# Embedding gathers, two field-interaction layers with pooling, and a three-layer network

A Trainium2 kernel in raw Bass, and a series of changes to it. Each change is traced through the code, then its result is given.

For each batch of 128 rows, `pool` gathers 39 embedding fields into `emb`, copies on the vector queue lay them out as four groups of four dimensions in `x0`, and `pool` multiplies field pairs one tile (one embedding dimension) at a time. The tensor queue transposes the pairs, forms the first interaction layer in `x1_bank`, and multiplies it by a high and low split of W2 into a ring of five `y_bank` banks. The scalar queue scales six bank groups of a tile and the vector queue accumulates the other four; vector folds then reduce the tile into `p2_part`, or for a batch's last tile into `p2_all`. A `Fori` loop runs all batches but the last, which is written out after it, and the pooled results and the dense features then pass through the top layers. Only counting semaphores order the queues, three of which start with credits: `act_scaled` with 3, `dve_read` with 2 and `folded` with 2.

## The inputs

The reference program's inputs, by name, type and shape:

~~~text
dense_ctx: float32 [1024, 16]
ids: int32 [1024, 39]
tbl_0: float32 [12500, 16]
tbl_1: float32 [125000, 16]
tbl_2: float32 [1250, 16]
tbl_3: float32 [125000, 16]
tbl_4: float32 [12500, 16]
tbl_5: float32 [125000, 16]
tbl_6: float32 [125000, 16]
tbl_7: float32 [1000, 16]
tbl_8: float32 [1250, 16]
tbl_9: float32 [12500, 16]
tbl_10: float32 [12500, 16]
tbl_11: float32 [1000, 16]
tbl_12: float32 [1000, 16]
tbl_13: float32 [125000, 16]
tbl_14: float32 [125000, 16]
tbl_15: float32 [125000, 16]
tbl_16: float32 [1000, 16]
tbl_17: float32 [125000, 16]
tbl_18: float32 [1250, 16]
tbl_19: float32 [1000, 16]
tbl_20: float32 [125000, 16]
tbl_21: float32 [1000, 16]
tbl_22: float32 [1250, 16]
tbl_23: float32 [12500, 16]
tbl_24: float32 [125000, 16]
tbl_25: float32 [125000, 16]
tbl_26: float32 [1250, 16]
tbl_27: float32 [1000, 16]
tbl_28: float32 [1250, 16]
tbl_29: float32 [12500, 16]
tbl_30: float32 [125000, 16]
tbl_31: float32 [1250, 16]
tbl_32: float32 [125000, 16]
tbl_33: float32 [1000, 16]
tbl_34: float32 [125000, 16]
tbl_35: float32 [1000, 16]
tbl_36: float32 [1000, 16]
tbl_37: float32 [12500, 16]
tbl_38: float32 [12500, 16]
W_top1: float32 [272, 512]
b_top1: float32 [512]
W_top2: float32 [512, 256]
b_top2: float32 [256]
W_top3: float32 [256, 1]
L0_rec_W1: float32 [128, 39, 39]
L0_rec_b1: float32 [128]
L0_rec_W2: float32 [128, 128, 39]
L0_rec_b2: float32 [128]
~~~

## The kernel

This version passes the check below.

~~~python
from contextlib import ExitStack
import concourse.bass as bass
from concourse import mybir
F32 = mybir.dt.float32
F32R = mybir.dt.float32r
U32 = mybir.dt.uint32
ALU = mybir.AluOpType
ACT = mybir.ActivationFunctionType
AX_X = mybir.AxisListType.X
P = 128
D = 16
BANK = 512
MB = BANK // P
RING = 5
ACT_CREDIT = 3
DVE_CREDIT = 2
FOLD_CREDIT = 2
PREP = 4
def build(nc, dense_ctx, ids, tables, W_top1, b_top1, W_top2, b_top2, W_top3, W1, b1, W2, b2, eye, out):
    B, DC = dense_ctx.shape
    S, M, _ = W1.shape
    NB = B // P
    SHIFTS = (M + 1) // 2
    PAIRS = SHIFTS * M
    CH = 7
    CK = (PAIRS + CH - 1) // CH
    EXT = M + SHIFTS - 1
    NG = (M + MB - 1) // MB
    H1, H2 = W_top1.shape[1], W_top2.shape[1]
    act_banks = [q for q in range(NG) if q % RING % 2 == 0]
    dve_banks = [q for q in range(NG) if q % RING % 2 == 1]
    NA, NV = len(act_banks), len(dve_banks)
    assert (S, NG, NA, NV, D) == (P, 2 * RING, 6, 4, 16)
    def fields(q):
        return range(MB * q, min(MB * q + MB, M))
    with ExitStack() as ctx:
        def sb(name, shape, dt=F32):
            return ctx.enter_context(nc.sbuf_tensor(name, shape, dt))
        def sem(name):
            return ctx.enter_context(nc.semaphore(name))
        y_bank = ctx.enter_context(nc.psum_tensor("y_bank", [P, RING, BANK], F32))
        turn_bank = ctx.enter_context(nc.psum_tensor("turn_bank", [P, 2, BANK], F32))
        x1_bank = ctx.enter_context(nc.psum_tensor("x1_bank", [P, BANK], F32))
        ident = sb("ident", [P, P])
        idx = sb("idx", [P, M], U32)
        emb = sb("emb", [P, M * D])
        x0 = sb("x0", [P, D // 4, 4, EXT])
        pairs = sb("pairs", [P, 2, CH * CK])
        pairs_t = sb("pairs_t", [P, 2, CH, 2 * P])
        w1_ext = sb("w1_ext", [P, EXT, EXT])
        w1_fold = sb("w1_fold", [P, CH * CK])
        w1_t = sb("w1_t", [P, CH, S])
        w2_raw = sb("w2_raw", [P, P, M])
        w2_high = sb("w2_high", [P, M * S], F32R)
        w2_low = sb("w2_low", [P, M * S], F32R)
        b1_col = sb("b1_col", [P, 1])
        b2_row = sb("b2_row", [P, S])
        x1_full = sb("x1_full", [P, D, P])
        x1_high = sb("x1_high", [P, 2, 2 * P], F32R)
        x1_low = sb("x1_low", [P, 2, 2 * P], F32R)
        scaled = sb("scaled", [P, 2, NA, BANK])
        pool_sum = sb("pool_sum", [P, 2, BANK])
        mac = sb("mac", [P, 2, 2 * S])
        fold4 = sb("fold4", [P, BANK])
        fold2 = sb("fold2", [P, 2 * S])
        fold1 = sb("fold1", [P, S])
        p2_part = sb("p2_part", [P, S])
        p1_all = sb("p1_all", [P, B])
        p2_all = sb("p2_all", [P, NB * S])
        p2_t = sb("p2_t", [P, B])
        dense = sb("dense", [P, NB, DC])
        dense_t = sb("dense_t", [P, B])
        wt1 = sb("wt1", [P, 3, H1])
        wt2 = sb("wt2", [P, H1 // P, H2])
        wt3 = sb("wt3", [P, H2 // P])
        bt1 = sb("bt1", [P, H1 // P])
        bt2 = sb("bt2", [P, H2 // P])
        h1 = sb("h1", [P, H1 // P, BANK])
        h2 = sb("h2", [P, H2 // P, BANK])
        y_row = sb("y_row", [1, B])
        ids_in = sem("ids_in")
        ident_in = sem("ident_in")
        w1_in = sem("w1_in")
        w2_in = sem("w2_in")
        small_in = sem("small_in")
        gathered = sem("gathered")
        w1_step = sem("w1_step")
        w1_turned = sem("w1_turned")
        w1_copied = sem("w1_copied")
        w2_turned = sem("w2_turned")
        w2_rounded = sem("w2_rounded")
        w2_split = sem("w2_split")
        dense_turned = sem("dense_turned")
        dense_copied = sem("dense_copied")
        staged = sem("staged")
        paired = sem("paired")
        turned = sem("turned")
        evacuated = sem("evacuated")
        l1_done = sem("l1_done")
        x1_rounded = sem("x1_rounded")
        x1_split = sem("x1_split")
        y_for_act = sem("y_for_act")
        y_for_dve = sem("y_for_dve")
        act_scaled = sem("act_scaled")
        mac_done = sem("mac_done")
        dve_read = sem("dve_read")
        pool_added = sem("pool_added")
        fold_step = sem("fold_step")
        folded = sem("folded")
        p1_reduced = sem("p1_reduced")
        p2_turned = sem("p2_turned")
        p2_copied = sem("p2_copied")
        top_sum = sem("top_sum")
        top_act = sem("top_act")
        y_out = sem("y_out")
        block = ctx.enter_context(nc.Block())
        @block.sync
        def _(sp):
            sp.dma_start(idx[:, :], ids[0:P, :]).then_inc(ids_in, 16)
            sp.dma_start(w1_ext[:, 0:M, 0:M], W1).then_inc(w1_in, 16)
            sp.dma_start(ident[:, :], eye).then_inc(ident_in, 16)
            sp.dma_start(w2_raw[:, :, :], W2).then_inc(w2_in, 16)
            small = [
                (b1_col[:, :], b1.rearrange("(s o) -> s o", o=1)),
                (b2_row[:, :], b2.rearrange("(o s) -> o s", o=1).to_broadcast([P, S])),
                (dense[:, :, :], dense_ctx.rearrange("(t p) c -> p t c", p=P)),
                (wt1[:, 0:2, :], W_top1[0:2 * P, :].rearrange("(c p) n -> p c n", p=P)),
                (wt1[0:DC, 2, :], W_top1[2 * P:2 * P + DC, :]),
                (wt2[:, :, :], W_top2.rearrange("(c p) n -> p c n", p=P)),
                (wt3[:, :], W_top3.rearrange("(c p) o -> p (c o)", p=P)),
                (bt1[:, :], b_top1.rearrange("(c p) -> p c", p=P)),
                (bt2[:, :], b_top2.rearrange("(c p) -> p c", p=P)),
            ]
            with nc.allow_non_contiguous_dma(reason="a few hundred bias and W_top3 elements"):
                for dst, src in small:
                    sp.dma_start(dst, src).then_inc(small_in, 16)
            with sp.Fori(0, NB - 1, 1) as i:
                sp.wait_ge(gathered, i * (16 * M) + 16 * M)
                sp.dma_start(idx[:, :], ids[bass.ds(i * P + P, P), :]).then_inc(ids_in, 16)
            sp.wait_ge(top_act, 2 * (H1 // P + H2 // P + 1))
            sp.dma_start(out.rearrange("b o -> o b"), y_row[:, :]).then_inc(y_out, 16)
            sp.wait_ge(y_out, 16)
        SMALL = 16 * 9
        @block.gpsimd
        def _(pool):
            def gather(f):
                pool.indirect_dma_start(emb[:, f * D:(f + 1) * D], None, tables[f],
                                        bass.IndirectOffsetOnAxis(ap=idx[:, f:f + 1], axis=0)).then_inc(gathered, 16)
            def products(i, t):
                i, t = (i + 1, t - D) if t >= D else (i, t)
                g, dd = t // 4, t % 4
                pool.wait_ge(staged, i * 8 + (2 * g + 2))
                if not (isinstance(i, int) and i == 0 and t < 2):
                    pool.wait_ge(turned, i * (2 * D) + (2 * t - 2))
                base = x0[:, g, dd, 0:M]
                near = base.unsqueeze(1).to_broadcast([P, SHIFTS, M])
                far = bass.AP(base.tensor, base.offset, [list(base.ap[0]), [1, SHIFTS], [1, M]])
                dst = pairs[:, t % 2, 0:PAIRS].rearrange("p (k h) -> p k h", h=M)
                pool.tensor_tensor(dst, near, far, ALU.mult).then_inc(paired, 1)
            def add_first(i, t):
                pool.wait_ge(act_scaled, i * (NA * D) + (NA * t + 2 + ACT_CREDIT))
                pool.wait_ge(folded, i * D + (t - 1 + FOLD_CREDIT))
                pool.tensor_tensor(pool_sum[:, t % 2, :], scaled[:, t % 2, 0, :], scaled[:, t % 2, 1, :],
                                   ALU.add).then_inc(pool_added, 1)
            FIRST, LAST = 1, 9
            share = [M * n // (LAST - FIRST + 1) for n in range(LAST - FIRST + 2)]
            def body(i, last=False):
                for t in range(D):
                    if not last and t == FIRST:
                        pool.wait_ge(staged, i * 8 + 8)
                        pool.wait_ge(ids_in, i * 16 + 32)
                    if not (last and t + PREP >= D):
                        products(i, t + PREP)
                    if not last and FIRST <= t <= LAST:
                        for f in range(share[t - FIRST], share[t - FIRST + 1]):
                            gather(f)
                    add_first(i, t)
            pool.wait_ge(ids_in, 16)
            for f in range(M):
                gather(f)
            pool.wait_ge(w1_step, 1)
            for t in range(PREP):
                products(0, t)
            with pool.Fori(0, NB - 1, 1) as i:
                body(i)
            body(NB - 1, last=True)
        @block.tensor
        def _(pe):
            def turn(i, t, half):
                i, t = (i + 1, t - D) if t >= D else (i, t)
                if half == 0:
                    pe.wait_ge(paired, i * D + (t + 1))
                if not (isinstance(i, int) and i == 0 and t == 0):
                    pe.wait_ge(evacuated, i * (2 * D) + (2 * t - 1 + half))
                chunks = range(0, 4) if half == 0 else range(4, CH)
                for n, c in enumerate(chunks):
                    mm = pe.transpose(turn_bank[0:CK, half, n * P:(n + 1) * P],
                                      pairs[:, t % 2, c * CK:(c + 1) * CK], ident[:, :])
                mm.then_inc(turned, 1)
            def layer1(i, pair, c):
                i, pair = (i + 1, pair - D // 2) if pair >= D // 2 else (i, pair)
                if c == 0:
                    pe.wait_ge(evacuated, i * (2 * D) + (4 * pair + 4))
                    if not (isinstance(i, int) and i == 0 and pair == 0):
                        pe.wait_ge(x1_rounded, i * (D // 2) + pair)
                mm = pe.matmul(x1_bank[:, 0:2 * P], w1_t[0:CK, c, :], pairs_t[0:CK, pair % 2, c, :],
                               start=(c == 0), stop=(c == CH - 1))
                if c == CH - 1:
                    mm.then_inc(l1_done, 1)
            def layer2(i, t, q):
                bank, n = q % RING, S * len(fields(q))
                if q == 0 and t % 2 == 0:
                    pe.wait_ge(x1_split, i * (D // 2) + (t // 2 + 1))
                if q in act_banks:
                    pe.wait_ge(act_scaled, i * (NA * D) + (NA * t + act_banks.index(q) + 1))
                else:
                    pe.wait_ge(dve_read, i * (NV * D) + (NV * t + dve_banks.index(q) + 1))
                cols = slice(MB * S * q, MB * S * q + n)
                high = x1_high[:, t // 2 % 2, t % 2 * P:(t % 2 + 1) * P]
                low = x1_low[:, t // 2 % 2, t % 2 * P:(t % 2 + 1) * P]
                dst = y_bank[:, bank, 0:n]
                pe.matmul(dst, low, w2_high[:, cols], start=True, stop=False)
                pe.matmul(dst, high, w2_low[:, cols], start=False, stop=False)
                mm = pe.matmul(dst, high, w2_high[:, cols], start=False, stop=True)
                mm.then_inc(y_for_act if q in act_banks else y_for_dve, 1)
            BEHIND = [
                {0: ("l1", 0), 1: ("turn", 0), 2: ("l1", 1), 4: ("l1", 2), 5: ("turn", 1), 7: ("l1", 3)},
                {0: ("l1", 4), 1: ("l1", 5), 2: ("l1", 6), 5: ("turn", 0), 7: ("turn", 1)},
            ]
            def body(i, last=False):
                for t in range(D):
                    for q in range(NG):
                        layer2(i, t, q)
                        what, n = BEHIND[t % 2].get(q, (None, 0))
                        if what == "l1" and not (last and t // 2 + 1 >= D // 2):
                            layer1(i, t // 2 + 1, n)
                        if what == "turn" and not (last and t + PREP >= D):
                            turn(i, t + PREP, n)
            pe.wait_ge(ident_in, 16)
            pe.wait_ge(w2_in, 16)
            for q in range(NG):
                if q >= RING:
                    pe.wait_ge(w2_split, q - RING + 1)
                for n, m in enumerate(fields(q)):
                    mm = pe.transpose(y_bank[:, q % RING, n * P:(n + 1) * P], w2_raw[:, :, m], ident[:, :])
                mm.then_inc(w2_turned, 1)
            pe.wait_ge(w1_step, 6)
            for c in range(CH):
                mm = pe.transpose(turn_bank[0:CK, c // 4, c % 4 * P:(c % 4 + 1) * P],
                                  w1_fold[:, c * CK:(c + 1) * CK], ident[:, :])
            mm.then_inc(w1_turned, 1)
            pe.wait_ge(small_in, SMALL)
            for half in range(2):
                if half:
                    pe.wait_ge(dense_copied, 1)
                for n in range(NB // 2):
                    mm = pe.transpose(x1_bank[0:DC, n * P:(n + 1) * P], dense[:, half * NB // 2 + n, :], ident[:, :])
                mm.then_inc(dense_turned, 1)
            pe.wait_ge(w1_copied, 1)
            for t in range(PREP):
                turn(0, t, 0)
                turn(0, t, 1)
            pe.wait_ge(dense_copied, 2)
            for c in range(CH):
                layer1(0, 0, c)
            pe.wait_ge(w2_split, NG)
            with pe.Fori(0, NB - 1, 1) as i:
                body(i)
            body(NB - 1, last=True)
            pe.wait_ge(folded, NB * D + FOLD_CREDIT)
            for half in range(2):
                for n in range(NB // 2):
                    b = half * NB // 2 + n
                    mm = pe.transpose(turn_bank[:, half, n * P:(n + 1) * P], p2_all[:, b * S:(b + 1) * S], ident[:, :])
                mm.then_inc(p2_turned, 1)
            pe.wait_ge(p1_reduced, NB)
            pe.wait_ge(act_scaled, NB * NA * D + ACT_CREDIT)
            step = 0
            for half in range(2):
                rows = slice(half * BANK, (half + 1) * BANK)
                pe.wait_ge(p2_copied, half + 1)
                for c in range(H1 // P):
                    if step >= RING:
                        pe.wait_ge(top_act, step - RING + 1)
                    dst = y_bank[:, step % RING, :]
                    cols = slice(c * P, (c + 1) * P)
                    pe.matmul(dst, wt1[:, 0, cols], p1_all[:, rows], start=True, stop=False)
                    pe.matmul(dst, wt1[0:DC, 2, cols], dense_t[0:DC, rows], start=False, stop=False)
                    pe.matmul(dst, wt1[:, 1, cols], p2_t[:, rows], start=False, stop=True).then_inc(top_sum, 1)
                    step += 1
                pe.wait_ge(top_act, step)
                for c in range(H2 // P):
                    for k in range(H1 // P):
                        mm = pe.matmul(y_bank[:, step % RING, :], wt2[:, k, c * P:(c + 1) * P], h1[:, k, :],
                                       start=(k == 0), stop=(k == H1 // P - 1))
                    mm.then_inc(top_sum, 1)
                    step += 1
                pe.wait_ge(top_act, step)
                for k in range(H2 // P):
                    mm = pe.matmul(y_bank[0:1, step % RING, :], wt3[:, k:k + 1], h2[:, k, :],
                                   start=(k == 0), stop=(k == H2 // P - 1))
                mm.then_inc(top_sum, 1)
                step += 1
        @block.scalar
        def _(act):
            def scale(i, t, a):
                q = act_banks[a]
                if a == 0:
                    act.wait_ge(folded, i * D + (t - 1 + FOLD_CREDIT))
                act.wait_ge(y_for_act, i * (NA * D) + (NA * t + a + 1))
                for n, m in enumerate(fields(q)):
                    ins = act.activation(scaled[:, t % 2, a, n * S:(n + 1) * S], y_bank[:, q % RING, n * S:(n + 1) * S],
                                         ACT.Copy, scale=x0[:, t // 4, t % 4, m:m + 1])
                ins.then_inc(act_scaled, 1)
            def evacuate(i, t, half):
                i, t = (i + 1, t - D) if t >= D else (i, t)
                act.wait_ge(turned, i * (2 * D) + (2 * t + half + 1))
                if t % 2 == 0 and half == 0 and not (isinstance(i, int) and i == 0 and t < 4):
                    act.wait_ge(l1_done, i * (D // 2) + (t // 2 - 1))
                c0, c1 = (0, 4) if half == 0 else (4, CH)
                act.activation(pairs_t[0:CK, t // 2 % 2, c0:c1, t % 2 * P:(t % 2 + 1) * P],
                               turn_bank[0:CK, half, 0:(c1 - c0) * P].rearrange("p (c n) -> p c n", n=P),
                               ACT.Copy).then_inc(evacuated, 1)
            def first_maps(i, pair):
                i, pair = (i + 1, pair - D // 2) if pair >= D // 2 else (i, pair)
                act.wait_ge(l1_done, i * (D // 2) + (pair + 1))
                if pair == 0 and not (isinstance(i, int) and i == 0):
                    act.wait_ge(p1_reduced, i)
                act.activation(x1_full[:, 2 * pair:2 * pair + 2, :],
                               x1_bank[:, 0:2 * P].rearrange("p (d n) -> p d n", n=P),
                               ACT.Relu, bias=b1_col[:, 0:1])
                act.activation(x1_high[:, pair % 2, :], x1_bank[:, 0:2 * P],
                               ACT.Relu, bias=b1_col[:, 0:1]).then_inc(x1_rounded, 1)
            BEHIND = [
                {1: ("evacuate", 0), 3: ("evacuate", 1)},
                {1: ("maps", 0), 3: ("evacuate", 0), 4: ("evacuate", 1)},
            ]
            def body(i, last=False):
                for t in range(D):
                    for a in range(NA):
                        scale(i, t, a)
                        what, n = BEHIND[t % 2].get(a, (None, 0))
                        if what == "maps" and not (last and t // 2 + 1 >= D // 2):
                            first_maps(i, t // 2 + 1)
                        if what == "evacuate" and not (last and t + PREP >= D):
                            evacuate(i, t + PREP, n)
            act.sem_inc(act_scaled, ACT_CREDIT)
            for q in range(NG):
                act.wait_ge(w2_turned, q + 1)
                n = S * len(fields(q))
                act.activation(w2_high[:, MB * S * q:MB * S * q + n], y_bank[:, q % RING, 0:n],
                               ACT.Copy).then_inc(w2_rounded, 1)
            act.wait_ge(w1_turned, 1)
            act.activation(w1_t[0:CK, 0:4, :], turn_bank[0:CK, 0, :].rearrange("p (c n) -> p c n", n=P), ACT.Copy)
            act.activation(w1_t[0:CK, 4:CH, :], turn_bank[0:CK, 1, 0:(CH - 4) * P].rearrange("p (c n) -> p c n", n=P),
                           ACT.Copy).then_inc(w1_copied, 1)
            act.wait_ge(small_in, SMALL)
            for half in range(2):
                act.wait_ge(dense_turned, half + 1)
                act.activation(dense_t[0:DC, half * BANK:(half + 1) * BANK], x1_bank[0:DC, :],
                               ACT.Copy).then_inc(dense_copied, 1)
            for t in range(PREP):
                evacuate(0, t, 0)
                evacuate(0, t, 1)
            first_maps(0, 0)
            with act.Fori(0, NB - 1, 1) as i:
                body(i)
            body(NB - 1, last=True)
            for half in range(2):
                act.wait_ge(p2_turned, half + 1)
                act.activation(p2_t[:, half * BANK:(half + 1) * BANK], turn_bank[:, half, :],
                               ACT.Copy).then_inc(p2_copied, 1)
            step = 0
            for half in range(2):
                for c in range(H1 // P):
                    act.wait_ge(top_sum, step + 1)
                    act.activation(h1[:, c, :], y_bank[:, step % RING, :], ACT.Relu,
                                   bias=bt1[:, c:c + 1]).then_inc(top_act, 1)
                    step += 1
                for c in range(H2 // P):
                    act.wait_ge(top_sum, step + 1)
                    act.activation(h2[:, c, :], y_bank[:, step % RING, :], ACT.Relu,
                                   bias=bt2[:, c:c + 1]).then_inc(top_act, 1)
                    step += 1
                act.wait_ge(top_sum, step + 1)
                act.activation(y_row[:, half * BANK:(half + 1) * BANK], y_bank[0:1, step % RING, :],
                               ACT.Copy).then_inc(top_act, 1)
                step += 1
        @block.vector
        def _(dve):
            def macs(i, t, v, part):
                i, t = (i + 1, t - D) if t >= D else (i, t)
                q = dve_banks[v]
                if part == 0:
                    dve.wait_ge(y_for_dve, i * (NV * D) + (NV * t + v + 1))
                for n in (2 * part, 2 * part + 1):
                    m = MB * q + n
                    src = y_bank[:, q % RING, n * S:(n + 1) * S]
                    dst = mac[:, t % 2, n % 2 * S:(n % 2 + 1) * S]
                    x = x0[:, t // 4, t % 4, m:m + 1]
                    if v == 0 and n == 1:
                        ins = dve.tensor_scalar(dst, src, x, None, ALU.mult)
                    else:
                        if n == 1:
                            dve.wait_ge(dve_read, i * (NV * D) + (NV * t + v + DVE_CREDIT))
                        elif v or n:
                            dve.wait_ge(mac_done, i * (3 * NV * D) + (3 * NV * t + 3 * v + max(n - 1, 0)))
                        first = b2_row[:, :] if v == 0 and n == 0 else dst
                        ins = dve.scalar_tensor_tensor(out=dst, in0=src, scalar=x, in1=first,
                                                       op0=ALU.mult, op1=ALU.add)
                    if n < 3:
                        ins.then_inc(mac_done, 1)
                    else:
                        ins.then_inc(dve_read, 1)
            def fold(i, t, step):
                mine = scaled[:, t % 2]
                done = NA * t + ACT_CREDIT
                if step:
                    dve.wait_ge(fold_step, i * (7 * D) + (7 * t + step))
                if step == 0:
                    dve.wait_ge(act_scaled, i * (NA * D) + (done + 4))
                    dve.tensor_tensor(fold4[:, :], mine[:, 2, :], mine[:, 3, :], ALU.add).then_inc(fold_step, 1)
                elif step == 1:
                    dve.wait_ge(act_scaled, i * (NA * D) + (done + 5))
                    dve.tensor_tensor(fold4[:, :], fold4[:, :], mine[:, 4, :], ALU.add).then_inc(fold_step, 1)
                elif step == 2:
                    n = S * len(fields(NG - 1))
                    dve.wait_ge(act_scaled, i * (NA * D) + (done + 6))
                    dve.tensor_tensor(fold4[:, 0:n], fold4[:, 0:n], mine[:, 5, 0:n], ALU.add).then_inc(fold_step, 1)
                elif step == 3:
                    dve.wait_ge(pool_added, i * D + (t + 1))
                    dve.tensor_tensor(fold4[:, :], fold4[:, :], pool_sum[:, t % 2, :], ALU.add).then_inc(fold_step, 1)
                elif step == 4:
                    dve.tensor_tensor(fold2[:, :], fold4[:, 0:2 * S], fold4[:, 2 * S:4 * S], ALU.add).then_inc(fold_step, 1)
                elif step == 5:
                    dve.wait_ge(dve_read, i * (NV * D) + (NV * t + NV + DVE_CREDIT))
                    dve.tensor_tensor(fold2[:, :], fold2[:, :], mac[:, t % 2, :], ALU.add).then_inc(fold_step, 1)
                elif step == 6:
                    dve.tensor_tensor(fold1[:, :], fold2[:, 0:S], fold2[:, S:2 * S], ALU.add).then_inc(fold_step, 1)
                elif t == 0:
                    dve.tensor_scalar(p2_part[:, :], fold1[:, :], 0.0, None, ALU.max).then_inc(folded, 1)
                else:
                    dve.wait_ge(folded, i * D + (t + FOLD_CREDIT))
                    dst = p2_part[:, :] if t < D - 1 else p2_all[:, bass.ds(i * S, S)]
                    dve.scalar_tensor_tensor(out=dst, in0=fold1[:, :], scalar=0.0, in1=p2_part[:, :],
                                             op0=ALU.max, op1=ALU.add).then_inc(folded, 1)
            def stage(g):
                src = emb[:, :].rearrange("p (m d) -> p d m", d=D)[:, 4 * g:4 * g + 4, :]
                dve.tensor_copy(x0[:, g, :, 0:M], src).then_inc(staged, 1)
                dve.tensor_copy(x0[:, g, :, M:EXT], src[:, :, 0:EXT - M]).then_inc(staged, 1)
            def low_part(i, pair):
                i, pair = (i + 1, pair - D // 2) if pair >= D // 2 else (i, pair)
                dve.wait_ge(x1_rounded, i * (D // 2) + (pair + 1))
                full = x1_full[:, 2 * pair:2 * pair + 2, :].rearrange("p d n -> p (d n)")
                dve.tensor_tensor(x1_low[:, pair % 2, :], full, x1_high[:, pair % 2, :].bitcast(F32),
                                  ALU.subtract).then_inc(x1_split, 1)
            def body(i, last=False):
                stage(3)
                for t in range(D):
                    for step in range(8):
                        if not (last and t == D - 1):
                            macs(i, t + 1, step // 2, step % 2)
                        fold(i, t, step)
                        if step == 5 and t % 2 == 0 and not (last and t == D - 2):
                            low_part(i, t // 2 + 1)
                    if not last and 10 <= t <= 12:
                        if t == 10:
                            dve.wait_ge(gathered, i * (16 * M) + 32 * M)
                        stage(t - 10)
                    if t == D - 3:
                        dve.tensor_reduce(p1_all[:, bass.ds(i * P, P)], x1_full[:, :, :].rearrange("p d n -> p n d"),
                                          AX_X, ALU.add).then_inc(p1_reduced, 1)
            dve.sem_inc(dve_read, DVE_CREDIT)
            dve.sem_inc(folded, FOLD_CREDIT)
            dve.memset(pairs[:, :, PAIRS:CH * CK], 0.0).then_inc(w1_step, 1)
            dve.memset(w1_fold[:, PAIRS:CH * CK], 0.0).then_inc(w1_step, 1)
            dve.wait_ge(w1_in, 16)
            W = EXT - M
            dve.tensor_copy(w1_ext[:, 0:M, M:EXT], w1_ext[:, 0:M, 0:W]).then_inc(w1_step, 1)
            dve.tensor_copy(w1_ext[:, M:EXT, 0:M], w1_ext[:, 0:W, 0:M]).then_inc(w1_step, 1)
            flat = w1_ext[:, 0, 0:M]
            part = list(flat.ap[0])
            over = bass.AP(flat.tensor, flat.offset + 1, [part, [1, SHIFTS - 1], [EXT + 1, M]])
            under = bass.AP(flat.tensor, flat.offset + EXT, [part, [EXT, SHIFTS - 1], [EXT + 1, M]])
            diag = bass.AP(flat.tensor, flat.offset, [part, [EXT + 1, M]])
            dve.tensor_copy(w1_fold[:, 0:M], diag).then_inc(w1_step, 1)
            dve.wait_ge(w1_step, 4)
            dve.tensor_tensor(w1_fold[:, M:PAIRS].rearrange("p (k h) -> p k h", h=M), over, under,
                              ALU.add).then_inc(w1_step, 1)
            dve.wait_ge(small_in, SMALL)
            for q in range(NG):
                dve.wait_ge(w2_rounded, q + 1)
                n = S * len(fields(q))
                cols = slice(MB * S * q, MB * S * q + n)
                dve.tensor_tensor(w2_low[:, cols], y_bank[:, q % RING, 0:n], w2_high[:, cols].bitcast(F32),
                                  ALU.subtract).then_inc(w2_split, 1)
            dve.wait_ge(gathered, 16 * M)
            for g in range(3):
                stage(g)
            low_part(0, 0)
            for step in range(8):
                macs(0, 0, step // 2, step % 2)
            with dve.Fori(0, NB - 1, 1) as i:
                body(i)
            body(NB - 1, last=True)
_TABLES = [f"tbl_{n}" for n in range(39)]
_INS = (["dense_ctx", "ids"] + _TABLES + ["W_top1", "b_top1", "W_top2", "b_top2", "W_top3",
        "L0_rec_W1", "L0_rec_b1", "L0_rec_W2", "L0_rec_b2"])
def kernel(**inputs):
    import numpy as _np
    import concourse.bacc as _bacc
    from concourse import mybir as _mybir
    from concourse.bass_utils import run_bass_kernel_spmd as _run
    nc = _bacc.Bacc("TRN2", target_bir_lowering=False, num_devices=1)
    arrays, aps = {}, {}
    for name in _INS + ["identity"]:
        a = _np.eye(128, dtype=_np.float32) if name == "identity" else _np.ascontiguousarray(inputs[name])
        arrays[f"in_{name}"] = a
        aps[name] = nc.dram_tensor(f"in_{name}", a.shape, _mybir.dt.from_np(a.dtype), kind="ExternalInput").ap()
    rows = inputs["ids"].shape[0]
    out = nc.dram_tensor("out_y", (rows, 1), _mybir.dt.float32, kind="ExternalOutput").ap()
    ids = aps["ids"].bitcast(_mybir.dt.uint32)
    build(nc, aps["dense_ctx"], ids, [aps[n] for n in _TABLES], aps["W_top1"], aps["b_top1"], aps["W_top2"],
          aps["b_top2"], aps["W_top3"], aps["L0_rec_W1"], aps["L0_rec_b1"], aps["L0_rec_W2"], aps["L0_rec_b2"],
          aps["identity"], out)
    r = _run(nc, [arrays], core_ids=[0])
    return r.results[0]["out_y"]
~~~

## The check

Each version is built for the chip and then run in the instruction-level simulator with its race detector on. The run must end, and the outputs must be finite and agree with the reference within bounds. A version can fail by a data race (a PSUM bank conflict among them), a semaphore race, a deadlock, NaN or inf, wrong values, a read of memory that it has not written, or a refusal by the build. The simulator fills memory that was never written with NaN and refuses most reads of bytes that still belong to an earlier tile.

## Change 1, to the kernel above

~~~diff
--- before.py
+++ after.py
@@ -131,9 +131,8 @@
                 (bt1[:, :], b_top1.rearrange("(c p) -> p c", p=P)),
                 (bt2[:, :], b_top2.rearrange("(c p) -> p c", p=P)),
             ]
-            with nc.allow_non_contiguous_dma(reason="a few hundred bias and W_top3 elements"):
-                for dst, src in small:
-                    sp.dma_start(dst, src).then_inc(small_in, 16)
+            for dst, src in small:
+                sp.dma_start(dst, src).then_inc(small_in, 16)
             with sp.Fori(0, NB - 1, 1) as i:
                 sp.wait_ge(gathered, i * (16 * M) + 16 * M)
                 sp.dma_start(idx[:, :], ids[bass.ds(i * P + P, P), :]).then_inc(ids_in, 16)
@@ -146,6 +145,10 @@
             def gather(f):
                 pool.indirect_dma_start(emb[:, f * D:(f + 1) * D], None, tables[f],
                                         bass.IndirectOffsetOnAxis(ap=idx[:, f:f + 1], axis=0)).then_inc(gathered, 16)
+            def stage(g):
+                src = emb[:, :].rearrange("p (m d) -> p d m", d=D)[:, 4 * g:4 * g + 4, :]
+                pool.tensor_copy(x0[:, g, :, 0:M], src).then_inc(staged, 1)
+                pool.tensor_copy(x0[:, g, :, M:EXT], src[:, :, 0:EXT - M]).then_inc(staged, 1)
             def products(i, t):
                 i, t = (i + 1, t - D) if t >= D else (i, t)
                 g, dd = t // 4, t % 4
@@ -162,23 +165,37 @@
                 pool.wait_ge(folded, i * D + (t - 1 + FOLD_CREDIT))
                 pool.tensor_tensor(pool_sum[:, t % 2, :], scaled[:, t % 2, 0, :], scaled[:, t % 2, 1, :],
                                    ALU.add).then_inc(pool_added, 1)
-            FIRST, LAST = 1, 9
+            def free_x0(i, tiles):
+                pool.wait_ge(act_scaled, i * (NA * D) + (NA * tiles + ACT_CREDIT))
+                pool.wait_ge(dve_read, i * (NV * D) + (NV * tiles + DVE_CREDIT))
+            FIRST, LAST = 1, 10
             share = [M * n // (LAST - FIRST + 1) for n in range(LAST - FIRST + 2)]
             def body(i, last=False):
                 for t in range(D):
-                    if not last and t == FIRST:
-                        pool.wait_ge(staged, i * 8 + 8)
-                        pool.wait_ge(ids_in, i * 16 + 32)
                     if not (last and t + PREP >= D):
                         products(i, t + PREP)
+                    if t == 0:
+                        free_x0(i, 0)
+                        stage(3)
+                        if not last:
+                            pool.wait_ge(staged, i * 8 + 8)
+                            pool.wait_ge(ids_in, i * 16 + 32)
                     if not last and FIRST <= t <= LAST:
                         for f in range(share[t - FIRST], share[t - FIRST + 1]):
                             gather(f)
+                    if not last and 11 <= t <= 13:
+                        if t == 11:
+                            pool.wait_ge(gathered, i * (16 * M) + 32 * M)
+                        free_x0(i, 4 * (t - 10))
+                        stage(t - 11)
                     add_first(i, t)
             pool.wait_ge(ids_in, 16)
             for f in range(M):
                 gather(f)
-            pool.wait_ge(w1_step, 1)
+            pool.wait_ge(gathered, 16 * M)
+            for g in range(3):
+                stage(g)
+            pool.wait_ge(w1_step, 8)
             for t in range(PREP):
                 products(0, t)
             with pool.Fori(0, NB - 1, 1) as i:
@@ -444,10 +461,6 @@
                     dst = p2_part[:, :] if t < D - 1 else p2_all[:, bass.ds(i * S, S)]
                     dve.scalar_tensor_tensor(out=dst, in0=fold1[:, :], scalar=0.0, in1=p2_part[:, :],
                                              op0=ALU.max, op1=ALU.add).then_inc(folded, 1)
-            def stage(g):
-                src = emb[:, :].rearrange("p (m d) -> p d m", d=D)[:, 4 * g:4 * g + 4, :]
-                dve.tensor_copy(x0[:, g, :, 0:M], src).then_inc(staged, 1)
-                dve.tensor_copy(x0[:, g, :, M:EXT], src[:, :, 0:EXT - M]).then_inc(staged, 1)
             def low_part(i, pair):
                 i, pair = (i + 1, pair - D // 2) if pair >= D // 2 else (i, pair)
                 dve.wait_ge(x1_rounded, i * (D // 2) + (pair + 1))
@@ -455,7 +468,6 @@
                 dve.tensor_tensor(x1_low[:, pair % 2, :], full, x1_high[:, pair % 2, :].bitcast(F32),
                                   ALU.subtract).then_inc(x1_split, 1)
             def body(i, last=False):
-                stage(3)
                 for t in range(D):
                     for step in range(8):
                         if not (last and t == D - 1):
@@ -463,10 +475,6 @@
                         fold(i, t, step)
                         if step == 5 and t % 2 == 0 and not (last and t == D - 2):
                             low_part(i, t // 2 + 1)
-                    if not last and 10 <= t <= 12:
-                        if t == 10:
-                            dve.wait_ge(gathered, i * (16 * M) + 32 * M)
-                        stage(t - 10)
                     if t == D - 3:
                         dve.tensor_reduce(p1_all[:, bass.ds(i * P, P)], x1_full[:, :, :].rearrange("p d n -> p n d"),
                                           AX_X, ALU.add).then_inc(p1_reduced, 1)
@@ -494,9 +502,7 @@
                 cols = slice(MB * S * q, MB * S * q + n)
                 dve.tensor_tensor(w2_low[:, cols], y_bank[:, q % RING, 0:n], w2_high[:, cols].bitcast(F32),
                                   ALU.subtract).then_inc(w2_split, 1)
-            dve.wait_ge(gathered, 16 * M)
-            for g in range(3):
-                stage(g)
+            dve.sem_inc(w1_step, 2)
             low_part(0, 0)
             for step in range(8):
                 macs(0, 0, step // 2, step % 2)
~~~

This change moves `stage` from the vector queue to `pool`, guards it with `free_x0`, spreads the gathers over one more tile, raises the `w1_step` wait with `dve.sem_inc(w1_step, 2)`, and drops `allow_non_contiguous_dma`. Two things are to be checked: whether every reader of an `x0` group has finished before `stage` overwrites it, and whether `w1_step` at 6 and at 8 implies the writes its waiters need.

`scale` on the scalar queue, `macs` on the vector queue and `products` on `pool` read `x0`. Before groups 0, 1 and 2 are rewritten, `free_x0(i, 4 * (t - 10))` waits for 4, 8 and 12 tiles of the batch: for group 0, 24 scaled banks plus 3 credits and 16 read banks plus 2. `free_x0(i, 0)` covers all of the previous batch before `stage(3)`. The `products` reads stand earlier on `pool`, and they are complete too: the scaled banks that `free_x0` awaits come after the tensor queue's waits for `paired`. This place holds.

Six vector instructions raise `w1_step`. The added 2 follow a wait for `w2_rounded` at 10, which needs `w2_split` at 5 from subtractions queued behind those six. So 6 means six writes, and 8 is reached.

The `small` loads now stand outside `nc.allow_non_contiguous_dma`. The first six sources end in a unit-step or one-element dimension. For `wt3`, `W_top3.rearrange("(c p) o -> p (c o)", p=P)` puts `c` last, with entries 128 elements apart. The Trainium skill's DMA page says such a dimension lowers to one descriptor per element. Without the permission the build refuses this `sp.dma_start(dst, src)`; on a chip the transfer would be slow, not wrong.

Verdict: the build refuses it.

Result: the version was refused by the build.

~~~text
ValueError: Your last dimension for in_W_top3 ap.ap=[[1, 128], [128, 2]] isn't contiguous! This results in O(n) DMAs for 1 element each. Fix or silence with `dma_start(..., allow_slow_non_contiguous=True)` or `with nc.allow_non_contiguous_dma(reason=...)`, which add [1, 1] padding
  line 529, in kernel: build(nc, aps["dense_ctx"], ids, [aps[n] for n in _TABLES], aps["W_top1"], aps["b_top1"], aps["W_top2"],
  line 117, in build: @block.sync
  line 135, in _: sp.dma_start(dst, src).then_inc(small_in, 16)
~~~

## Change 2, to the kernel above

~~~diff
--- before.py
+++ after.py
@@ -162,7 +162,10 @@
                 pool.wait_ge(folded, i * D + (t - 1 + FOLD_CREDIT))
                 pool.tensor_tensor(pool_sum[:, t % 2, :], scaled[:, t % 2, 0, :], scaled[:, t % 2, 1, :],
                                    ALU.add).then_inc(pool_added, 1)
-            FIRST, LAST = 1, 9
+            def free_x0(i, tiles):
+                pool.wait_ge(act_scaled, i * (NA * D) + (NA * tiles + ACT_CREDIT))
+                pool.wait_ge(dve_read, i * (NV * D) + (NV * tiles + DVE_CREDIT))
+            FIRST, LAST = 1, 10
             share = [M * n // (LAST - FIRST + 1) for n in range(LAST - FIRST + 2)]
             def body(i, last=False):
                 for t in range(D):
~~~

This change defines a `free_x0` helper on `pool` and sets `LAST` to 10, so that `share` divides the next batch's gathers over ten tiles instead of nine. Two things are to be checked: whether the gathers issued at tile 10 can complete without waiting on work behind the vector queue's `gathered` wait, and whether `share` still covers each of the `M` fields exactly once.

At tile 10 `pool` runs `products(i, 14)`, then the last gathers, then `add_first(i, 10)`; `gather` itself has no wait. The vector queue reaches `dve.wait_ge(gathered, i * (16 * M) + 32 * M)` only after its folds of tile 10. Step 3 of those folds waits for `pool_added` at `i * D + 11`, which `add_first(i, 10)` supplies. Since that instruction follows the gathers on `pool`, all of them have been issued before the vector queue stops at `gathered`. Their remaining needs, `staged` at `i * 8 + 8` and the new ids, were met at tile 1. No circle forms, and `emb` is overwritten only after all four groups of its old contents were copied.

With `M` = 39, `share` is 0, 3, 7, 11, 15, 19, 23, 27, 31, 35, 39. Tiles 1 to 10 take consecutive ranges of it, three fields and then four at a time, and the largest index is 10 in a list of 11. Each field is gathered once, so a batch adds 39 × 16 = 624, the step of the `gathered` waits inside the loops. `free_x0` is only defined.

Verdict: it passes the check.

Result: the version passed the check.

## Change 3, on top of change 2

~~~diff
--- before.py
+++ after.py
@@ -131,9 +131,8 @@
                 (bt1[:, :], b_top1.rearrange("(c p) -> p c", p=P)),
                 (bt2[:, :], b_top2.rearrange("(c p) -> p c", p=P)),
             ]
-            with nc.allow_non_contiguous_dma(reason="a few hundred bias and W_top3 elements"):
-                for dst, src in small:
-                    sp.dma_start(dst, src).then_inc(small_in, 16)
+            for dst, src in small:
+                sp.dma_start(dst, src).then_inc(small_in, 16)
             with sp.Fori(0, NB - 1, 1) as i:
                 sp.wait_ge(gathered, i * (16 * M) + 16 * M)
                 sp.dma_start(idx[:, :], ids[bass.ds(i * P + P, P), :]).then_inc(ids_in, 16)
@@ -146,6 +145,10 @@
             def gather(f):
                 pool.indirect_dma_start(emb[:, f * D:(f + 1) * D], None, tables[f],
                                         bass.IndirectOffsetOnAxis(ap=idx[:, f:f + 1], axis=0)).then_inc(gathered, 16)
+            def stage(g):
+                src = emb[:, :].rearrange("p (m d) -> p d m", d=D)[:, 4 * g:4 * g + 4, :]
+                pool.tensor_copy(x0[:, g, :, 0:M], src).then_inc(staged, 1)
+                pool.tensor_copy(x0[:, g, :, M:EXT], src[:, :, 0:EXT - M]).then_inc(staged, 1)
             def products(i, t):
                 i, t = (i + 1, t - D) if t >= D else (i, t)
                 g, dd = t // 4, t % 4
@@ -169,19 +172,30 @@
             share = [M * n // (LAST - FIRST + 1) for n in range(LAST - FIRST + 2)]
             def body(i, last=False):
                 for t in range(D):
-                    if not last and t == FIRST:
-                        pool.wait_ge(staged, i * 8 + 8)
-                        pool.wait_ge(ids_in, i * 16 + 32)
                     if not (last and t + PREP >= D):
                         products(i, t + PREP)
+                    if t == 0:
+                        free_x0(i, 0)
+                        stage(3)
+                        if not last:
+                            pool.wait_ge(staged, i * 8 + 8)
+                            pool.wait_ge(ids_in, i * 16 + 32)
                     if not last and FIRST <= t <= LAST:
                         for f in range(share[t - FIRST], share[t - FIRST + 1]):
                             gather(f)
+                    if not last and 11 <= t <= 13:
+                        if t == 11:
+                            pool.wait_ge(gathered, i * (16 * M) + 32 * M)
+                        free_x0(i, 4 * (t - 10))
+                        stage(t - 11)
                     add_first(i, t)
             pool.wait_ge(ids_in, 16)
             for f in range(M):
                 gather(f)
-            pool.wait_ge(w1_step, 1)
+            pool.wait_ge(gathered, 16 * M)
+            for g in range(3):
+                stage(g)
+            pool.wait_ge(w1_step, 8)
             for t in range(PREP):
                 products(0, t)
             with pool.Fori(0, NB - 1, 1) as i:
@@ -447,10 +461,6 @@
                     dst = p2_part[:, :] if t < D - 1 else p2_all[:, bass.ds(i * S, S)]
                     dve.scalar_tensor_tensor(out=dst, in0=fold1[:, :], scalar=0.0, in1=p2_part[:, :],
                                              op0=ALU.max, op1=ALU.add).then_inc(folded, 1)
-            def stage(g):
-                src = emb[:, :].rearrange("p (m d) -> p d m", d=D)[:, 4 * g:4 * g + 4, :]
-                dve.tensor_copy(x0[:, g, :, 0:M], src).then_inc(staged, 1)
-                dve.tensor_copy(x0[:, g, :, M:EXT], src[:, :, 0:EXT - M]).then_inc(staged, 1)
             def low_part(i, pair):
                 i, pair = (i + 1, pair - D // 2) if pair >= D // 2 else (i, pair)
                 dve.wait_ge(x1_rounded, i * (D // 2) + (pair + 1))
@@ -458,7 +468,6 @@
                 dve.tensor_tensor(x1_low[:, pair % 2, :], full, x1_high[:, pair % 2, :].bitcast(F32),
                                   ALU.subtract).then_inc(x1_split, 1)
             def body(i, last=False):
-                stage(3)
                 for t in range(D):
                     for step in range(8):
                         if not (last and t == D - 1):
@@ -466,10 +475,6 @@
                         fold(i, t, step)
                         if step == 5 and t % 2 == 0 and not (last and t == D - 2):
                             low_part(i, t // 2 + 1)
-                    if not last and 10 <= t <= 12:
-                        if t == 10:
-                            dve.wait_ge(gathered, i * (16 * M) + 32 * M)
-                        stage(t - 10)
                     if t == D - 3:
                         dve.tensor_reduce(p1_all[:, bass.ds(i * P, P)], x1_full[:, :, :].rearrange("p d n -> p n d"),
                                           AX_X, ALU.add).then_inc(p1_reduced, 1)
@@ -497,9 +502,6 @@
                 cols = slice(MB * S * q, MB * S * q + n)
                 dve.tensor_tensor(w2_low[:, cols], y_bank[:, q % RING, 0:n], w2_high[:, cols].bitcast(F32),
                                   ALU.subtract).then_inc(w2_split, 1)
-            dve.wait_ge(gathered, 16 * M)
-            for g in range(3):
-                stage(g)
             low_part(0, 0)
             for step in range(8):
                 macs(0, 0, step // 2, step % 2)
~~~

This change moves `stage` and its calls from the vector queue to `pool`, places `free_x0` before the in-loop copies, has `pool` wait for `w1_step` at 8 before its first products, and drops `allow_non_contiguous_dma`. Two things are to be checked: whether each `x0` group is free of readers when `stage` rewrites it, and whether the increments of `w1_step` add up to the awaited count.

`scale`, `macs` and `products` read `x0`. Groups 0 to 2 are rewritten after `free_x0(i, 4 * (t - 10))`, which for group 0 needs 24 scaled banks plus 3 credits and 16 read banks plus 2. Group 3 is rewritten after `free_x0(i, 0)`, which covers every tile of earlier batches. The `products` reads stand earlier on `pool`, and they are complete too: the scaled banks that `free_x0` awaits come after the tensor queue's waits for `paired`. The groups are free.

`w1_step` is raised by two memsets, two `w1_ext` copies, the diagonal copy and the sum, each by 1. Nothing else raises it, so it ends at 6, while `pool.wait_ge(w1_step, 8)` stands before `products(0, 0)`. When run, `pool` would stop there, `paired` would stay 0, and `turn(0, 0, 0)` would wait forever.

The program does not get as far as running. The loads of `small` have lost `nc.allow_non_contiguous_dma`, and the source of `wt3`, `W_top3.rearrange("(c p) o -> p (c o)", p=P)`, has `c` last at a step of 128 elements. The build checks each transfer as `sp.dma_start(dst, src)` creates it and refuses this one, a slow but harmless transfer on a chip. Building precedes running, so this fault is met first.

Verdict: the build refuses it.

Result: the version was refused by the build.

~~~text
ValueError: Your last dimension for in_W_top3 ap.ap=[[1, 128], [128, 2]] isn't contiguous! This results in O(n) DMAs for 1 element each. Fix or silence with `dma_start(..., allow_slow_non_contiguous=True)` or `with nc.allow_non_contiguous_dma(reason=...)`, which add [1, 1] padding
  line 528, in kernel: build(nc, aps["dense_ctx"], ids, [aps[n] for n in _TABLES], aps["W_top1"], aps["b_top1"], aps["W_top2"],
  line 117, in build: @block.sync
  line 135, in _: sp.dma_start(dst, src).then_inc(small_in, 16)
~~~

## Change 4, to the kernel above

~~~diff
--- before.py
+++ after.py
@@ -131,9 +131,8 @@
                 (bt1[:, :], b_top1.rearrange("(c p) -> p c", p=P)),
                 (bt2[:, :], b_top2.rearrange("(c p) -> p c", p=P)),
             ]
-            with nc.allow_non_contiguous_dma(reason="a few hundred bias and W_top3 elements"):
-                for dst, src in small:
-                    sp.dma_start(dst, src).then_inc(small_in, 16)
+            for dst, src in small:
+                sp.dma_start(dst, src).then_inc(small_in, 16)
             with sp.Fori(0, NB - 1, 1) as i:
                 sp.wait_ge(gathered, i * (16 * M) + 16 * M)
                 sp.dma_start(idx[:, :], ids[bass.ds(i * P + P, P), :]).then_inc(ids_in, 16)
~~~

This change takes the loop that issues the nine `small` loads out of the `nc.allow_non_contiguous_dma` context, keeping the transfers and their order. Two things are to be checked: whether the build accepts the strided sources of `wt3`, `bt1` and `bt2` outside that context, and whether `small_in` still reaches `SMALL` only once all nine transfers have landed.

The list `small` holds nine transfers, and the context's reason names those that needed it: bias and `W_top3` elements. The sources of `b1_col`, `b2_row`, `dense`, both parts of `wt1`, and `wt2` end in a unit-step dimension or one of a single element. The seventh, `W_top3.rearrange("(c p) o -> p (c o)", p=P)`, fills `wt3[:, :]`. With `p` moved to the front, `c` is the last dimension, and its `H2 // P` entries lie 128 elements apart.

The Trainium skill's DMA page says that a non-contiguous last dimension lowers to one descriptor per element. The context was the code's explicit permission for that. Outside it the build refuses the load of `wt3` at `sp.dma_start(dst, src)`; `bt1` and `bt2`, with `(c p) -> p c`, have the same form but come later in the list. On a chip the few elements would only move slowly.

The count itself is intact. Nine transfers add 16 each, and `SMALL` is `16 * 9`, 144, so a waiter passes only on all nine. It does not help, because no program is produced.

Verdict: the build refuses it.

Result: the version was refused by the build.

~~~text
ValueError: Your last dimension for in_W_top3 ap.ap=[[1, 128], [128, 2]] isn't contiguous! This results in O(n) DMAs for 1 element each. Fix or silence with `dma_start(..., allow_slow_non_contiguous=True)` or `with nc.allow_non_contiguous_dma(reason=...)`, which add [1, 1] padding
  line 522, in kernel: build(nc, aps["dense_ctx"], ids, [aps[n] for n in _TABLES], aps["W_top1"], aps["b_top1"], aps["W_top2"],
  line 117, in build: @block.sync
  line 135, in _: sp.dma_start(dst, src).then_inc(small_in, 16)
~~~
